# Decoder layer: linear attention, feed-forward, cross-attention, top-2 mixture of experts

A Trainium2 kernel in raw Bass, and a series of changes to it. Each change is traced through the code, then its result is given.

The kernel takes NSEQ sequences through the pipelined stages that `turn` calls `a` (feature-map attention), `f` (feed-forward), `b` (cross-attention) and `r` (expert routing), so that one turn works on different sequences in different stages. Each engine runs its own instruction stream over fixed SBUF tensors and eight PSUM banks, and counting semaphores order the engines and the dependent instructions of one engine. For routing, the Vector engine picks two experts per token from `logits`, and Pool turns the counts into table places through `carry`, `upto` and `sums` and scatters assignment numbers into a DRAM table. After the last turn the table is read back, and a loop over slot tiles gathers token rows, runs the chosen expert on each tile and scatters the results. A final loop adds the two gated expert rows to every token in `X`.

## The inputs

The reference program's inputs, by name, type and shape:

~~~text
x: float32 [16, 256, 256]
ctx_1024: float32 [16, 256, 256]
L0_attn_Wq: float32 [256, 256]
L0_attn_Wk: float32 [256, 256]
L0_attn_Wv: float32 [256, 256]
L0_attn_Wo: float32 [256, 256]
L0_attn_omega: float32 [128, 64]
L0_attn_W1: float32 [256, 1024]
L0_attn_b1: float32 [1024]
L0_attn_W2: float32 [1024, 256]
L0_attn_b2: float32 [256]
L0_attn_gamma: float32 [256]
L0_attn_beta: float32 [256]
L0_xattn_edge_index: int32 [2, 16]
L0_xattn_Wq: float32 [256, 256]
L0_xattn_bq: float32 [256]
L0_xattn_Wk: float32 [256, 256]
L0_xattn_bk: float32 [256]
L0_xattn_Wv: float32 [256, 256]
L0_xattn_bv: float32 [256]
L0_ffn_Wg: float32 [16, 256]
L0_ffn_W1: float32 [16, 256, 176]
L0_ffn_W2: float32 [16, 176, 256]
L0_ffn_W3: float32 [16, 256, 176]
~~~

## The kernel

This version passes the check below. Parts that the changes do not touch are left out, as marked.

~~~python
from contextlib import ExitStack
import concourse.bass as bass
from concourse import mybir
F32 = mybir.dt.float32
F32R = mybir.dt.float32r
I32 = mybir.dt.int32
ALU = mybir.AluOpType
ACT = mybir.ActivationFunctionType
AX_X = mybir.AxisListType.X
P = 128
LN_EPS = 1e-5
ATTN_LN_EPS = 1e6
FEAT_EPS = 1e-6
def decoder(nc, x, ctxT, WqT, WkT, Wv, Wo, omegaT, W1, b1, W2, b2, gamma, beta,
            xWqT, xbq, xWkT, xbk, xWvT, xbv, WgT, E1, E3, E2, out):
    NSEQ, S, D = x.shape
    DC = D // P
    TS = S // P
    NT = NSEQ * TS
    DH, M = omegaT.shape
    H = D // DH
    FF = W1.shape[1]
    FC = FF // P
    NE = WgT.shape[1]
    INTER = E1.shape[2]
    IR = INTER - P
    TOPK = 2
    SLOT_TILES = NT * TOPK + NE
    NASSIGN = NT * P * TOPK
    SCORE_SCALE = float(D) ** -0.5
    PHI_SCALE = float(M) ** -0.5
    PROJ_SCALE = float(DH) ** -0.25
    V1W = DH + 1
    ATW = S + P
    assert DC == 2 and TS == 2 and H * P == 512 and M == P and FC == 8
    xn3_dram = nc.dram_tensor("xn3_rows", (NT * P, D), F32, kind="Internal").ap()
    y_dram = nc.dram_tensor("expert_rows", (NASSIGN + SLOT_TILES * P, D), F32, kind="Internal").ap()
    x_v = x.rearrange("b (t p) d -> p (b t) d", p=P)
    out_v = out.rearrange("b (t p) d -> p (b t) d", p=P)
    ctx_v = ctxT.rearrange("b (c p) s -> p b c s", p=P)
    TABLE_ROWS = NE * NT + 1
    table_dram = nc.dram_tensor("assignments", (TABLE_ROWS, P), F32, kind="Internal").ap()
    table_flat = table_dram.rearrange("r (c o) -> (r c) o", o=1)
    xn3_v = xn3_dram.rearrange("(t p) d -> p t d", p=P)
    y_v = y_dram[0:NASSIGN, :].rearrange("(t p j) d -> p t (j d)", p=P, j=TOPK)
    with ExitStack() as stack:
        def sb(name, shape, dt=F32):
            return stack.enter_context(nc.sbuf_tensor(name, shape, dt))
        def sem(name):
            return stack.enter_context(nc.semaphore(name))
        X = sb("X", [P, NT, D])
        wg_sb = sb("wg_sb", [P, DC, NE])
        b1_sb = sb("b1_sb", [P, FC])
        gam_sb = sb("gam_sb", [P, DC])
        bet_sb = sb("bet_sb", [P, DC])
        bq_sb = sb("bq_sb", [P, DC])
        bk_sb = sb("bk_sb", [P, DC])
        b2_sb = sb("b2_sb", [P, D])
        bv_sb = sb("bv_sb", [P, D])
        ident = sb("ident", [P, P])
        mask = sb("mask", [P, ATW])
        before = sb("before", [P, P])
        ones = sb("ones", [P, P])
        halfneg = sb("halfneg", [P, TS])
        eps_ln = sb("eps_ln", [P, TS])
        eps_attn = sb("eps_attn", [P, TS])
        feat_eps = sb("feat_eps", [P, 1])
        back = sb("back", [P, TS, NE])
        part_no = sb("part_no", [P, 1])
        place0 = sb("place0", [P, NE])
        assign_no = sb("assign_no", [P, NT, TOPK])
        dump_no = sb("dump_no", [P, SLOT_TILES])
        logits, eq, masked, oh, upto = (sb(n, [P, TS, NE]) for n in ("logits", "eq", "masked", "oh", "upto"))
        hot = sb("hot", [P, TOPK, TS, NE])
        best, pick = sb("best", [P, TOPK, TS]), sb("pick", [P, TOPK, TS])
        counts = sb("counts", [P, 2 * TS, NE])
        carry = sb("carry", [P, TS, NE])
        sums = sb("sums", [P, TOPK, TS, NE])
        place_i = sb("place_i", [P, TOPK, TS], I32)
        assign = sb("assign", [P, TS * TOPK])
        stat = sb("stat", [P, 4, TS, 6])
        mv = sb("mv", [P, 4, TS, 2])
        veps = sb("veps", [P, 4, TS])
        rstd = sb("rstd", [P, 4, TS])
        nmax = sb("nmax", [P, 4, H])
        den = sb("den", [P, TS, H])
        rden = sb("rden", [P, TS, H])
        snmax = sb("snmax", [P, TS])
        ssum = sb("ssum", [P, TS])
        rsum = sb("rsum", [P, TS])
        gap, egap, gden, gate1, gate2 = (sb(n, [P, NT]) for n in ("gap", "egap", "gden", "gate1", "gate2"))
        need_i, need_s = sb("need_i", [P, NE], I32), sb("need_s", [P, NE], I32)
        total, need, cum_a, cum_b, ended, ended_need = (sb(n, [P, NE]) for n in (
            "total", "need", "cum_a", "cum_b", "ended", "ended_need"))
        expert_of_tile, first_tile, row_f, row_g = (sb(n, [P, 1]) for n in (
            "expert_of_tile", "first_tile", "row_f", "row_g"))
        row_i = sb("row_i", [P, 1], I32)
        by_tile = sb("by_tile", [P, P])
        table, empty, scat_f, gath_f = (sb(n, [P, SLOT_TILES]) for n in ("table", "empty", "scat_f", "gath_f"))
        scat_i, gath_i, gath_j = (sb(n, [P, SLOT_TILES], I32) for n in ("scat_i", "gath_i", "gath_j"))
        expert_i = sb("expert_i", [1, SLOT_TILES], I32)
        early_scope = ExitStack()
        def sb1(name, shape, dt=F32, scope=early_scope):
            return scope.enter_context(nc.sbuf_tensor(name, shape, dt))
        def pair(name, n):
            return tuple(sb1(f"{name}_{part}", [P, n], F32R)[:, :] for part in ("hi", "lo"))
        def cut(tiles, pattern, **sizes):
            return tuple(t.rearrange(pattern, **sizes) for t in tiles)
        wq, wk = (cut(pair(n, DC * H * M), "p (c n) -> p c n", c=DC) for n in ("wq", "wk"))
        wv, wo = (cut(pair(n, DC * D), "p (c n) -> p c n", c=DC) for n in ("wv", "wo"))
        w1 = cut(pair("w1", DC * FF), "p (c n) -> p c n", c=DC)
        w2 = cut(pair("w2", FC * D), "p (c n) -> p c n", c=FC)
        phi = sb1("phi", [P, 4, H, M])
        qpT = sb1("qpT", [P, H, S])
        kpT = sb1("kpT", [P, H, S])
        freed_cols = 2 * (2 * DC * H * M + 2 * DC * D + DC * FF + FC * D) + 4 * H * M + 2 * H * S
        with ExitStack() as raw_scope:
            raw_wT = sb1("raw_wT", [DH, 2 * H * D + M], F32, raw_scope)
            raw_v, raw_o = (sb1(f"raw_{n}", [P, DC, D], F32, raw_scope) for n in "vo")
            raw_w1 = sb1("raw_w1", [P, DC, FF], F32, raw_scope)
            raw_w2 = sb1("raw_w2", [P, FC, D], F32, raw_scope)
            raw_xq, raw_xk, raw_xv = (sb1(f"raw_x{n}", [P, DC, D], F32, raw_scope) for n in "qkv")
        fT = cut(pair("fT", FC * S), "p (f s) -> p f s", f=FC)
        freed_cols += 2 * FC * S
        xn2T, kT, qT, v2, prT, ctx = (cut(pair(n, DC * S), "p (c s) -> p c s", c=DC) for n in (
            "xn2T", "kT", "qT", "v2", "prT", "ctx"))
        xwq, xwk, xwv = (cut(pair(n, DC * D), "p (c n) -> p c n", c=DC) for n in ("xwq", "xwk", "xwv"))
        xnT, hT, attnT = (cut(pair(n, DC * S), "p (c s) -> p c s", c=DC) for n in ("xnT", "hT", "attnT"))
        xn_next, xn, attn, y, xn2, pr, xn3, xn3T, ctx_raw = (sb1(n, [P, TS, D])[:, :, :] for n in (
            "xn_next", "xn", "attn", "y", "xn2", "pr", "xn3", "xn3T", "ctx_raw"))
        relu = sb1("relu", [P, 2, 2, S])
        v1 = sb1("v1", [P, TS, H, V1W])
        zero_rows = relu[:, :, :, :].rearrange("p a b s -> p (a b s)")[:, 0:TABLE_ROWS]
        aT = phi[:, :, :, :].rearrange("p g h m -> p (g h m)")[:, 0:H * ATW].rearrange("p (h s) -> p h s", h=H)
        early_scope.close()
        e13_sb = sb("e13_sb", [P, DC, NE, 2 * INTER])
        e2a_sb = sb("e2a_sb", [P, NE, D])[:, :, :]
        e2b_sb = sb("e2b_sb", [P, NE, D])[:, :, :]
        fill = freed_cols - DC * NE * 2 * INTER - 2 * NE * D
        assert fill > 0
# ... lines 141 to 143 left out
        def carve(n):
            place[0] += n
            return narrow[:, place[0] - n:place[0]]
        GB = 8
        PER = 16 // GB
        LAG = 2
# ... lines 150 to 154 left out
        hidT = carve(2 * 2 * P).rearrange("p (u c s) -> p u c s", u=2, c=2)
        gidx = sb("gidx", [P, GB], I32)
        sidx = sb("sidx", [P, GB], I32)
        place[0] = 0
        YB = 4
        yl = carve(YB * TS * TOPK * D).rearrange("p (u t j d) -> p u t j d", u=YB, t=TS, j=TOPK)
        ps = stack.enter_context(nc.psum_tensor("ps", [P, 8, 512], F32))
        fuse_loaded, attn_loaded, ffn_loaded, cross_loaded = (sem(n) for n in (
# ... lines 163 to 193 left out
        xn3T_ps, xn3T_ready = sem("xn3T_ps"), sem("xn3T_ready")
        logit_ps, logit_ready = sem("logit_ps"), sem("logit_ready")
        chosen = sem("chosen")
        ranked = sem("ranked")
        routed = sem("routed")
        (table_zero, table_cleared, oh_ready, rank_ps, counts_ready, hot_used, assign_ready, place_ready, placed,
         gap_ready, egap_ready, row_ready, expert_ps, table_loaded, table_ps, plan_ready) = (sem(n) for n in (
             "table_zero", "table_cleared", "oh_ready", "rank_ps", "counts_ready", "hot_used", "assign_ready",
             "place_ready", "placed", "gap_ready", "egap_ready", "row_ready", "expert_ps", "table_loaded",
             "table_ps", "plan_ready"))
        gidx_ready, sidx_ready = sem("gidx_ready"), sem("sidx_ready")
# ... lines 205 to 209 left out
        part_ready, sum_ready, out_stored = sem("part_ready"), sem("sum_ready"), sem("out_stored")
        held = sem("held")
        N_CONST = 15
        N_SPLIT = 14
        def hold(eng, s, value):
            eng.wait_ge(s, value)
            eng.sem_inc(held)
        def in_turns(eng, turn):
            for i in range(3):
# ... lines 219 to 225 left out
        def in_groups(step, eng):
            for u in range(GB):
                step(u, u, False)
            with eng.Fori(1, SLOT_TILES // GB - 1) as g:
                for u in range(GB):
                    step(g * GB + u, u, False)
            for u in range(GB):
                step(SLOT_TILES - GB + u, u, True)
        def first(n):
            return isinstance(n, int) and n == 0
        def tiles_of(seq):
            return bass.ds(seq * TS, TS)
        block = stack.enter_context(nc.Block())
        @block.sync
        def _(sp):
            def load(dst, src, s):
                sp.dma_start(dst, src).then_inc(s, 16)
            def load_x(n):
                if not first(n):
                    sp.wait_ge(x_loaded, n * 16)
                sp.dma_start(X[:, tiles_of(n), :], x_v[:, tiles_of(n), :]).then_inc(x_loaded, 16)
# ... lines 247 to 270 left out
            def load_experts():
                sp.wait_ge(w2_ps, NSEQ)
                for c in range(DC):
                    for n, w in enumerate((E1, E3)):
                        load(e13_sb[:, c, :, n * INTER:(n + 1) * INTER],
                             w[:, c * P:(c + 1) * P, :].rearrange("e p i -> p e i"), em_loaded)
                load(e2a_sb, E2[:, 0:P, :].rearrange("e p d -> p e d"), e2_loaded)
                load(e2b_sb[0:IR], E2[:, P:INTER, :].rearrange("e p d -> p e d"), e2_loaded)
            def turn(i, a, f, b, r, nxt):
                if nxt is not None:
                    load_x(nxt)
                if b is not None:
                    if not (isinstance(b, int) and b == NSEQ - 1):
                        sp.wait_ge(ctx_ready, b + 1)
                        sp.dma_start(ctx_raw, ctx_v[:, bass.ds(b + 1, 1), :, :]
                                     .rearrange("p b c s -> p (b c) s")).then_inc(ctx_loaded, 16)
                    sp.wait_ge(xn3_ready, b + 1)
                    sp.dma_start(xn3_v[:, tiles_of(b), :], xn3).then_inc(xn3_stored, 16)
                if isinstance(i, int) and i == NSEQ:
                    load_experts()
            in_turns(sp, turn)
            for u in range(GB):
                sp.wait_ge(scattered[u], 16 * (SLOT_TILES // GB))
            sp.wait_ge(yg_ready, SLOT_TILES)
            def fetch(n, u):
                if not (isinstance(n, int) and n < YB):
                    sp.wait_ge(sum_ready, n - YB + 1)
                sp.dma_start(yl[:, u].rearrange("p t j d -> p t (j d)"), y_v[:, tiles_of(n), :])\
                    .then_inc(y_loaded[u], 16)
            for u in range(YB):
                fetch(u, u)
            with sp.Fori(1, NSEQ // YB) as g:
                for u in range(YB):
                    fetch(g * YB + u, u)
        @block.gpsimd
        def _(pool):
            pool.memset(ones[:, :], 1.0).then_inc(blank, 1)
            pool.memset(halfneg[:, :], -0.5).then_inc(const_ready, 1)
            pool.memset(eps_ln[:, :], LN_EPS).then_inc(const_ready, 1)
            pool.memset(eps_attn[:, :], ATTN_LN_EPS).then_inc(const_ready, 1)
            pool.memset(feat_eps[:, :], FEAT_EPS).then_inc(const_ready, 1)
            pool.memset(v1[:, :, :, DH:V1W], 1.0).then_inc(const_ready, 1)
            pool.memset(mask[:, :], 1.0).then_inc(blank, 1)
            pool.wait_ge(blank, 2)
            pool.affine_select(out=ident[:, :], in_=ones[:, :], compare_op=ALU.is_equal, fill=0.0, base=0,
                               pattern=[[-1, P]], channel_multiplier=1).then_inc(const_ready, 1)
            pool.affine_select(out=before[:, :], in_=ones[:, :], compare_op=ALU.is_gt, fill=0.0, base=0,
                               pattern=[[1, P]], channel_multiplier=-1).then_inc(const_ready, 1)
            for lo in (0, S):
                pool.affine_select(out=mask[:, lo:lo + P], in_=mask[:, lo:lo + P], compare_op=ALU.is_ge, fill=0.0,
                                   base=0, pattern=[[1, P]], channel_multiplier=-1).then_inc(const_ready, 1)
            fl = {"allow_small_or_imprecise_dtypes": True}
            pool.iota(back[:, :, :], pattern=[[0, TS], [-1, NE]], base=NE, channel_multiplier=0, **fl)\
                .then_inc(const_ready, 1)
            pool.iota(part_no[:, :], pattern=[[1, 1]], base=0, channel_multiplier=1, **fl).then_inc(const_ready, 1)
            for c in (place0[:, :], carry[:, 0, :]):
                pool.iota(c, pattern=[[NT * P, NE]], base=0, channel_multiplier=0, **fl).then_inc(const_ready, 1)
            pool.iota(assign_no[:, :, :], pattern=[[P * TOPK, NT], [1, TOPK]], base=1, channel_multiplier=TOPK, **fl)\
                .then_inc(const_ready, 1)
            pool.iota(dump_no[:, :], pattern=[[P, SLOT_TILES]], base=NASSIGN + 1, channel_multiplier=1, **fl)\
                .then_inc(const_ready, 1)
            pool.memset(zero_rows, 0.0).then_inc(table_zero, 1)
            pool.wait_ge(const_ready, N_CONST)
            pool.wait_ge(ffn_loaded, 16 * 6)
            pool.wait_ge(cross_loaded, 16 * 7)
            def root(n, seq, eps):
                pool.wait_ge(mv_ready[n], seq + 1)
                pool.tensor_tensor(veps[:, n, :], mv[:, n, :, 1], eps[:, :], ALU.add).then_inc(veps_ready[n], 1)
                pool.wait_ge(veps_ready[n], seq + 1)
                pool.tensor_tensor(rstd[:, n, :], veps[:, n, :], halfneg[:, :], ALU.pow).then_inc(rstd_ready[n], 1)
            def add_bias(seq, row, after, done):
                hold(pool, after, seq + 1)
                xs = X[:, tiles_of(seq), :]
                pool.tensor_tensor(xs, xs, row[:, :].unsqueeze(1).broadcast_to([P, TS, D]), ALU.add).then_inc(done, 1)
            def split_ctx(seq):
                hold(pool, ctx_loaded, (seq + 1) * 16)
                pool.tensor_copy(ctx[0], ctx_raw).then_inc(ctx_hi, 1)
                hold(pool, ctx_hi, seq + 1)
                pool.tensor_tensor(ctx[1], ctx_raw, ctx[0].bitcast(F32), ALU.subtract).then_inc(ctx_ready, 1)
            RANK_STEPS = 3 + 4
            def place_assignments(r):
                step = [0]
                def then(ins):
                    step[0] += 1
                    ins.then_inc(ranked, 1)
                    pool.wait_ge(ranked, r * RANK_STEPS + step[0])
                if first(r):
                    pool.wait_ge(table_cleared, 16)
                else:
                    hold(pool, placed, r * 16 * TOPK * TS)
                pool.tensor_copy(assign[:, :], assign_no[:, tiles_of(r), :].rearrange("p t j -> p (t j)"))\
                    .then_inc(assign_ready, 1)
                pool.wait_ge(counts_ready, r + 1)
                then(pool.tensor_tensor(carry[:, 1, :], carry[:, 0, :], counts[:, TS, :], ALU.add))
                then(pool.tensor_tensor(upto[:, :, :], carry[:, :, :], counts[:, 0:TS, :], ALU.add))
                then(pool.tensor_tensor(carry[:, 0, :], carry[:, 1, :], counts[:, TS + 1, :], ALU.add))
                for j in range(TOPK):
                    last = pool.tensor_tensor(sums[:, j, :, :], hot[:, j, :, :], upto[:, :, :], ALU.mult)
                last.then_inc(hot_used, 1)
                pool.wait_ge(hot_used, r + 1)
                n = NE
                while n > 1:
                    n //= 2
                    then(pool.tensor_tensor(sums[:, :, :, 0:n], sums[:, :, :, 0:n], sums[:, :, :, n:2 * n], ALU.add))
                pool.sem_inc(held)
                pool.tensor_copy(place_i[:, :, :], sums[:, :, :, 0]).then_inc(place_ready, 1)
                hold(pool, place_ready, r + 1)
                hold(pool, assign_ready, r + 1)
                for j in range(TOPK):
                    for t in range(TS):
                        n = t * TOPK + j
                        pool.indirect_dma_start(table_flat, bass.IndirectOffsetOnAxis(place_i[:, j, t:t + 1], 0),
                                                assign[:, n:n + 1], None).then_inc(placed, 16)
            def turn(i, a, f, b, r, nxt):
                if a is not None:
                    hold(pool, xn_ready, a + 1)
                    if not first(a):
                        hold(pool, y_ready, a)
                    pool.tensor_copy(xn, xn_next).then_inc(xn_kept, 1)
                    add_bias(a, b2_sb, xn_ready, xb2_ready)
                if isinstance(i, int) and i == 1:
                    pool.wait_ge(split_lo, N_SPLIT)
                    split_ctx(0)
                if b is not None:
                    add_bias(b, bv_sb, xn2_ready, xbv_ready)
                    if not (isinstance(b, int) and b == NSEQ - 1):
                        hold(pool, v2_ps, b + 1)
                        split_ctx(b + 1)
                if r is not None:
                    place_assignments(r)
                if nxt is not None:
                    root(0, nxt, eps_ln)
                if b is not None:
                    root(3, b, eps_ln)
                if f is not None:
                    root(2, f, eps_ln)
                if a is not None:
                    root(1, a, eps_attn)
            root(0, 0, eps_ln)
            in_turns(pool, turn)
            pool.wait_ge(placed, NSEQ * 16 * TOPK * TS)
            pool.wait_ge(row_ready, 1)
            pool.indirect_dma_start(by_tile[:, :], None, table_dram, bass.IndirectOffsetOnAxis(row_i[:, :], 0))\
                .then_inc(table_loaded, 16)
            pool.wait_ge(plan_ready, 1)
            pool.wait_ge(xn3_stored, 16 * NSEQ)
            def gather(s, u):
                if not (isinstance(s, int) and s < GB):
                    hold(pool, xgT_ps, s - GB + 1)
                pool.tensor_copy(gidx[:, u:u + 1], gath_i[:, bass.ds(s, 1)]).then_inc(gidx_ready, 1)
                hold(pool, gidx_ready, s + 1)
                pool.indirect_dma_start(xg[:, u, :], None, xn3_dram, bass.IndirectOffsetOnAxis(gidx[:, u:u + 1], 0))\
                    .then_inc(gathered[u], 16)
            def scatter(s, u):
                if not (isinstance(s, int) and s < GB):
                    hold(pool, scattered[u], (s - u) * PER)
                pool.tensor_copy(sidx[:, u:u + 1], scat_i[:, bass.ds(s, 1)]).then_inc(sidx_ready, 1)
                hold(pool, sidx_ready, s + 1)
                hold(pool, yg_ready, s + 1)
                pool.indirect_dma_start(y_dram, bass.IndirectOffsetOnAxis(sidx[:, u:u + 1], 0), yg[:, u, :], None)\
                    .then_inc(scattered[u], 16)
            for s in range(GB):
                gather(s, s)
            def slot_tiles(s, u, last):
                if not last:
                    gather(s + GB, u)
                if not (isinstance(s, int) and s < LAG):
                    scatter(s - LAG, (u - LAG) % GB)
            in_groups(slot_tiles, pool)
            for u in range(GB - LAG, GB):
                scatter(SLOT_TILES - GB + u, u)
            for u in range(GB):
                pool.wait_ge(scattered[u], 16 * (SLOT_TILES // GB))
        @block.tensor
        def _(pe):
            def mm(out_, lhsT, rhs, start=True, stop=True):
                return pe.matmul(out_, lhsT, rhs, start=start, stop=stop)
            def turn_tiles(bank, src):
                for c in range(DC):
                    for t in range(TS):
                        lo = c * S + t * P
                        last = pe.transpose(ps[:, bank, lo:lo + P], src[:, t, c * P:(c + 1) * P], ident[:, :])
                return last
            def mm3(out_, lhsT, rhs, at_l, at_r, start, stop):
                mm(out_, lhsT[0][at_l], rhs[0][at_r], start, False)
                mm(out_, lhsT[0][at_l], rhs[1][at_r], False, False)
                return mm(out_, lhsT[1][at_l], rhs[0][at_r], False, stop)
            def cols(c, lo, n):
                return (slice(None), c, slice(lo, lo + n))
            def by_token(bank, srcT, w):
                for t in range(TS):
                    for c in range(DC):
                        last = mm3(ps[:, bank, t * D:(t + 1) * D], srcT, w, cols(c, t * P, P), cols(c, 0, D),
                                   c == 0, c == DC - 1)
                return last
            def by_feature(bank, srcT, w):
                for e in range(DC):
                    for c in range(DC):
                        last = mm3(ps[:, bank, e * S:(e + 1) * S], w, srcT, cols(c, e * P, P), cols(c, 0, S),
                                   c == 0, c == DC - 1)
                return last
# ... lines 472 to 479 left out
            def turn_next(a):
                pe.wait_ge(xn_ready, a + 1)
                turn_tiles(5, xn_next).then_inc(xnT_ps, 1)
            def turn(i, a, f, b, r, nxt):
# ... lines 484 to 486 left out
                def project(g, w):
                    t = g % TS
                    for c in range(DC):
                        last = mm3(ps[:, g, :], xnT, w, cols(c, t * P, P), cols(c, 0, H * M), c == 0, c == DC - 1)
                    last.then_inc(proj_ps, 1)
                def ffn_in(g, bank):
                    for n in range(2):
                        for c in range(DC):
                            last = mm3(ps[:, bank, n * S:(n + 1) * S], w1, hT, cols(c, (2 * g + n) * P, P),
                                       cols(c, 0, S), c == 0, c == DC - 1)
                    last.then_inc(w1_ps, 1)
# ... lines 498 to 501 left out
                if b is not None:
                    pe.wait_ge(ctx_ready, b + 1)
                    by_feature(7, ctx, xwk).then_inc(k_ps, 1)
                    if not first(b):
                        pe.wait_ge(logit_ready, b)
                    pe.wait_ge(xn2_ready, b + 1)
                    turn_tiles(6, xn2).then_inc(xn2T_ps, 1)
# ... lines 509 to 551 left out
                def ffn_out(t, lo, hi):
                    for ff in range(lo, hi):
                        last = mm3(ps[:, 4, t * D:(t + 1) * D], fT, w2, cols(ff, t * P, P), cols(ff, 0, D),
                                   ff == 0, ff == FC - 1)
                    return last
# ... lines 557 to 629 left out
            def expert_of(s):
                return pe.value_load(expert_i[0:1, bass.ds(s, 1)], min_val=0, max_val=NE - 1)
            def turn_rows(s, u):
                pe.wait_ge(gathered[u], (s - u) * PER + 16)
                for c in range(DC):
                    last = pe.transpose(ps[:, u % 2, c * P:(c + 1) * P], xg[:, u, c * P:(c + 1) * P], ident[:, :])
                last.then_inc(xgT_ps, 1)
            def up(s, u):
                e = expert_of(s)
                pe.wait_ge(xgT_ready, s + 1)
                for c in range(DC):
                    last = mm(ps[:, 2 + u % 2, 0:2 * INTER], xgT[:, u % 2, c, :],
                              e13_sb[:, c, bass.ds(e, 1), :].rearrange("p e i -> p (e i)"), c == 0, c == DC - 1)
                last.then_inc(e13_ps, 1)
            def turn_hidden(s, u):
                pe.wait_ge(hid_ready, s + 1)
                pe.transpose(ps[:, 4 + u % 2, 0:P], hid[:, u % 2, 0:P], ident[:, :])
                pe.transpose(ps[0:IR, 4 + u % 2, P:2 * P], hid[:, u % 2, P:INTER], ident[:, :]).then_inc(hidT_ps, 1)
            def down(s, u):
# ... lines 649 to 651 left out
                pe.wait_ge(hidT_ready, s + 1)
                mm(ps[:, 6 + u % 2, 0:D], hidT[:, u % 2, 0, :], e2a_sb[:, bass.ds(e, 1), :]
                   .rearrange("p e d -> p (e d)"), True, False)
                mm(ps[:, 6 + u % 2, 0:D], hidT[0:IR, u % 2, 1, :], e2b_sb[0:IR, bass.ds(e, 1), :]
                   .rearrange("p e d -> p (e d)"), False, True).then_inc(e2_ps, 1)
            turn_rows(0, 0)
# ... lines 658 to 671 left out
            def copy(out_, in_):
                return act.activation(out_, in_, ACT.Copy)
            def bank(n):
                return ps[:, n, :].rearrange("p (a b) -> p a b", a=2)
# ... lines 676 to 680 left out
            def copy_next(a):
                act.wait_ge(xnT_ps, a + 1)
                copy(xnT[0], bank(5)).then_inc(xnT_hi, 1)
# ... lines 684 to 692 left out
                def features(g):
                    act.wait_ge(nmax_ready, a * 4 + (g + 1))
                    for h in range(H):
                        last = act.activation(phi[:, g, h, :], ps[:, g, h * M:(h + 1) * M], ACT.Exp,
                                              bias=nmax[:, g, h:h + 1])
                    last.then_inc(phi_ready, 1)
# ... lines 699 to 791 left out
            def gate_half(s, u):
                if not (isinstance(s, int) and s < 2):
                    act.wait_ge(hid_ready, s - 1)
                act.wait_ge(e13_ps, s + 1)
                act.activation(silu[:, u % 2, :], ps[:, 2 + u % 2, 0:INTER], ACT.Silu).then_inc(silu_ready, 1)
            def rows_out(s, u):
                if not (isinstance(s, int) and s < GB):
                    act.wait_ge(scattered[u], (s - u) * PER)
                act.wait_ge(e2_ps, s + 1)
                copy(yg[:, u, :], ps[:, 6 + u % 2, 0:D]).then_inc(yg_ready, 1)
            gate_half(0, 0)
            def slot_tiles(s, u, last):
                if not (last and u + 1 >= GB):
                    gate_half(s + 1, (u + 1) % GB)
                if not first(s):
                    rows_out(s - 1, (u - 1) % GB)
# ... lines 808 to 814 left out
        def _(dve):
            def bank(n):
                return ps[:, n, :].rearrange("p (a b) -> p a b", a=2)
            def x_tile(seq, t):
                return X[:, bass.ds(seq * TS + t, 1), :].rearrange("p t d -> p (t d)")
            def ln_stats(n, seq, src):
                for t in range(TS):
# ... lines 822 to 827 left out
            def ln_apply(n, seq, src, dst, done):
                dve.wait_ge(mv_ready[n], seq + 1)
                dve.wait_ge(rstd_ready[n], seq + 1)
                for t in range(TS):
                    last = dve.tensor_scalar(dst[:, t, :], src(t), mv[:, n, t, 0:1], rstd[:, n, t:t + 1],
                                             ALU.subtract, ALU.mult)
                last.then_inc(done, 1)
            def rest(dst, whole, hi, waits, value, done):
                dve.wait_ge(waits, value)
                dve.tensor_tensor(dst, whole, hi.bitcast(F32), ALU.subtract).then_inc(done, 1)
            def rest_biased(dst, whole, bias, hi, waits, value, done):
                dve.wait_ge(waits, value)
                for c in range(DC):
                    last = dve.scalar_tensor_tensor(dst[:, c, :], whole[:, c, :], bias[:, c:c + 1],
                                                    hi[:, c, :].bitcast(F32), ALU.add, ALU.subtract)
                last.then_inc(done, 1)
            dve.wait_ge(const_ready, N_CONST)
            hold(dve, x_loaded, 16)
            ln_stats(0, 0, lambda t: x_tile(0, t))
            ln_apply(0, 0, lambda t: x_tile(0, t), xn_next, xn_ready)
            for n, w in enumerate((wq, wk)):
                for c in range(DC):
                    dve.wait_ge(split_hi, 2 * n + c + 1)
                    dve.scalar_tensor_tensor(w[1][:, c, :], ps[:, 2 * n + c, :], PROJ_SCALE,
                                             w[0][:, c, :].bitcast(F32), ALU.mult, ALU.subtract).then_inc(split_lo, 1)
            for n, (w, raw) in enumerate(((wv, raw_v), (wo, raw_o))):
                rest(w[1], raw[:, :, :], w[0], split_hi, 5 + n, split_lo)
            def rest_next(a):
                rest(xnT[1], bank(5), xnT[0], xnT_hi, a + 1, xnT_ready)
            rest_next(0)
            CHOICE_STEPS = 4 + 1 + 4
            def choose(r, j, scores):
                step = [j * 5]
                def then(ins):
                    step[0] += 1
                    ins.then_inc(chosen, 1)
                    dve.wait_ge(chosen, r * CHOICE_STEPS + step[0])
                then(dve.tensor_reduce(best[:, j, :], scores[:, :, :], AX_X, ALU.max))
                for t in range(TS):
                    last = dve.scalar_tensor_tensor(eq[:, t, :], scores[:, t, :], best[:, j, t:t + 1], back[:, t, :],
                                                    ALU.is_equal, ALU.mult)
                then(last)
                then(dve.tensor_reduce(pick[:, j, :], eq[:, :, :], AX_X, ALU.max))
                then(dve.tensor_tensor(hot[:, j], back[:, :, :], pick[:, j, :].unsqueeze(2).broadcast_to([P, TS, NE]),
                                       ALU.is_equal))
                if j == 0:
                    then(dve.scalar_tensor_tensor(masked[:, :, :], hot[:, 0], -3e38, scores[:, :, :],
                                                  ALU.mult, ALU.add))
            def turn(i, a, f, b, r, nxt):
                def row_max(g):
                    dve.wait_ge(proj_ps, a * 4 + (g + 1))
                    dve.tensor_reduce(nmax[:, g, :], ps[:, g, :].rearrange("p (h m) -> p h m", h=H), AX_X, ALU.max,
                                      negate=True).then_inc(nmax_ready, 1)
                def hidden(g):
                    rest(fT[1][:, 2 * g:2 * g + 2, :], relu[:, g % 2], fT[0][:, 2 * g:2 * g + 2, :],
                         relu_ready, f * 4 + (g + 1), fT_ready)
                if a is not None:
                    row_max(0)
                if f is not None:
                    ln_apply(1, f, lambda t: y[:, t, :], y, z_ready)
                if b is not None:
                    rest_biased(kT[1], bank(7), bk_sb, kT[0], kT_hi, b + 1, kT_ready)
                if b is not None:
                    rest(xn2T[1], bank(6), xn2T[0], xn2T_hi, b + 1, xn2T_ready)
                if a is not None:
                    row_max(1)
                if f is not None:
                    rest(hT[1], bank(4), hT[0], hT_hi, f + 1, hT_ready)
                if b is not None:
                    rest_biased(qT[1], bank(6), bq_sb, qT[0], qT_hi, b + 1, qT_ready)
                if r is not None:
                    if not first(r):
                        dve.wait_ge(hot_used, r)
                    dve.wait_ge(logit_ready, r + 1)
                    choose(r, 0, logits)
                if b is not None:
                    dve.wait_ge(score_ps, b + 1)
                    dve.tensor_reduce(snmax[:, :], bank(7), AX_X, ALU.max, negate=True).then_inc(snmax_ready, 1)
                if f is not None:
                    hidden(0)
                if r is not None:
                    choose(r, 1, masked)
                    dve.tensor_tensor(oh[:, :, :], hot[:, 0], hot[:, 1], ALU.add).then_inc(oh_ready, 1)
                    dve.tensor_tensor(gap[:, tiles_of(r)], best[:, 1, :], best[:, 0, :], ALU.subtract)\
                        .then_inc(gap_ready, 1)
                if f is not None:
                    hidden(1)
                if b is not None:
                    rest(v2[1], bank(6), v2[0], v2_hi, b + 1, v2_ready)
                if f is not None:
                    hidden(2)
                    hidden(3)
                if a is not None:
                    row_max(2)
                    row_max(3)
                if b is not None:
                    rest(prT[1], bank(7), prT[0], prT_hi, b + 1, prT_ready)
                    dve.wait_ge(pr_ready, b + 1)
                    dve.reciprocal(rsum[:, :], ssum[:, :]).then_inc(rsum_ready, 1)
                if nxt is not None:
                    hold(dve, x_loaded, (nxt + 1) * 16)
                    ln_stats(0, nxt, lambda t: x_tile(nxt, t))
                if a is not None:
                    for n in range(2):
                        dve.wait_ge(kpT_ps, a * 2 + (n + 1))
                        last = dve.tensor_scalar(kpT[:, 2 * n:2 * n + 2, :], bank(2 + n), PHI_SCALE, FEAT_EPS,
                                                 ALU.mult, ALU.add)
                    last.then_inc(kpT_ready, 1)
                if b is not None:
                    dve.wait_ge(av_ps, b + 1)
                    dve.wait_ge(xbv_ready, b + 1)
                    dve.wait_ge(rsum_ready, b + 1)
                    for t in range(TS):
                        last = dve.scalar_tensor_tensor(x_tile(b, t), bank(6)[:, t, :], rsum[:, t:t + 1], x_tile(b, t),
                                                        ALU.mult, ALU.add)
                    last.then_inc(x2_ready, 1)
                if a is not None:
                    for h in range(H):
                        dve.wait_ge(aT_ps, a * 4 + (h + 1))
                        dve.tensor_tensor(aT[:, h, :], ps[:, h, 0:ATW], mask[:, :], ALU.mult).then_inc(aT_ready, 1)
                if b is not None:
                    hold(dve, x2_ready, b + 1)
                    ln_stats(3, b, lambda t: x_tile(b, t))
                if nxt is not None:
                    dve.wait_ge(xn_kept, nxt)
                    ln_apply(0, nxt, lambda t: x_tile(nxt, t), xn_next, xn_ready)
                if b is not None:
                    if not first(b):
                        dve.wait_ge(xn3_stored, b * 16)
                    ln_apply(3, b, lambda t: x_tile(b, t), xn3, xn3_ready)
                if a is not None:
                    num = ps[:, 0:TS, 0:H * V1W].rearrange("p t (h d) -> p t h d", h=H)
                    dve.wait_ge(num_ps, a + 1)
                    dve.tensor_scalar(den[:, :, :], num[:, :, :, DH], FEAT_EPS, None, ALU.add).then_inc(den_ready, 1)
                    dve.wait_ge(den_ready, a + 1)
# ... lines 963 to 977 left out
                if b is not None:
                    hold(dve, logit_ps, b + 1)
                    dve.tensor_copy(logits[:, :, :],
                                    ps[:, 6, 0:TS * NE].rearrange("p (t e) -> p t e", e=NE)).then_inc(logit_ready, 1)
                if a is not None:
                    dve.wait_ge(wo_ps, a + 1)
# ... lines 984 to 1008 left out
            def then(ins):
                steps[0] += 1
                ins.then_inc(routed, 1)
                dve.wait_ge(routed, steps[0])
# ... lines 1013 to 1047 left out
            def rows_in(s, u):
                dve.wait_ge(xgT_ps, s + 1)
                dve.tensor_copy(xgT[:, u % 2], ps[:, u % 2, 0:D].rearrange("p (c s) -> p c s", c=DC))\
                    .then_inc(xgT_ready, 1)
            def product(s, u):
                dve.wait_ge(silu_ready, s + 1)
                dve.tensor_tensor(hid[:, u % 2, :], ps[:, 2 + u % 2, INTER:2 * INTER], silu[:, u % 2, :], ALU.mult)\
                    .then_inc(hid_ready, 1)
            def hidden_in(s, u):
                if not (isinstance(s, int) and s < 2):
                    dve.wait_ge(e2_ps, s - 1)
                dve.wait_ge(hidT_ps, s + 1)
                dve.tensor_copy(hidT[:, u % 2, 0, :], ps[:, 4 + u % 2, 0:P])
                dve.tensor_copy(hidT[0:IR, u % 2, 1, :], ps[0:IR, 4 + u % 2, P:2 * P]).then_inc(hidT_ready, 1)
# ... lines 1062 to 1064 left out
            def slot_tiles(s, u, last):
                if not (last and u + 2 >= GB):
                    rows_in(s + 2, (u + 2) % GB)
                if not (last and u + 1 >= GB):
                    product(s + 1, (u + 1) % GB)
                hidden_in(s, u)
            in_groups(slot_tiles, dve)
            with dve.Fori(0, NSEQ // YB) as g:
                for u in range(YB):
                    n = g * YB + u
                    dve.wait_ge(y_loaded[u], g * 16 + 16)
                    for j, gate, done in ((0, gate1, part_ready), (1, gate2, sum_ready)):
                        for t in range(TS):
                            last = dve.scalar_tensor_tensor(x_tile(n, t), yl[:, u, t, j, :],
                                                            gate[:, bass.ds(n * TS + t, 1)], x_tile(n, t),
                                                            ALU.mult, ALU.add)
                        last.then_inc(done, 1)
                        if j == 0:
                            dve.wait_ge(part_ready, n + 1)
def kernel(**inputs):
# ... lines 1085 to 1087 left out
    def flat(name):
        return np.ascontiguousarray(inputs[name])
    def turned(name, axes=None):
        return np.ascontiguousarray(np.transpose(inputs[name], axes))
    def by_partition(name):
        return np.ascontiguousarray(inputs[name].reshape(-1, P).T)
# ... lines 1094 to 1119 left out
    aps = {n: nc.dram_tensor(f"in_{n}", a.shape, mybir.dt.from_np(a.dtype), kind="ExternalInput").ap()
           for n, a in arrays.items()}
    out = nc.dram_tensor("out", inputs["x"].shape, F32, kind="ExternalOutput").ap()
# ... lines 1123 to 1126 left out
~~~

## The check

Each version is built for the chip and then run in the instruction-level simulator with its race detector on. The run must end, and the outputs must be finite and agree with the reference within bounds. A version can fail by a data race (a PSUM bank conflict among them), a semaphore race, a deadlock, NaN or inf, wrong values, a read of memory that it has not written, or a refusal by the build. The simulator fills memory that was never written with NaN and refuses most reads of bytes that still belong to an earlier tile.

## Change 1, to the kernel above

~~~diff
--- before.py
+++ after.py
@@ -347,7 +347,7 @@
                 pool.tensor_copy(ctx[0], ctx_raw).then_inc(ctx_hi, 1)
                 hold(pool, ctx_hi, seq + 1)
                 pool.tensor_tensor(ctx[1], ctx_raw, ctx[0].bitcast(F32), ALU.subtract).then_inc(ctx_ready, 1)
-            RANK_STEPS = 3 + 4
+            RANK_STEPS = 3 + 3
             def place_assignments(r):
                 step = [0]
                 def then(ins):
~~~

The change lowers `RANK_STEPS`, the per-call stride of the `ranked` thresholds in `place_assignments`, from `3 + 4` to `3 + 3`. Two things are to be checked: whether `RANK_STEPS` equals the number of `then` calls one `place_assignments` makes, its halving loop over `NE` included, and whether each wait on `ranked` holds back reads of `carry`, `upto` and `sums` until the preceding Pool write has completed in every `r`.

One call of `place_assignments` hands three adds to `then`: into `carry[:, 1, :]`, into `upto` and into `carry[:, 0, :]`. The loop `while n > 1:` adds one more per halving. The `4` in the passing kernel's `3 + 4` counts four halvings, so `NE` is 16 and `n` takes the values 8, 4, 2 and 1. Each `then` increments `ranked` once, so a call makes 7 increments while its thresholds advance by only 6.

At r = 0 the thresholds run from 1 to 7, each add is waited for, and `ranked` ends at 7. At r = 1 the first `then` issues the add that writes `carry[:, 1, :]`, and its wait asks for 1 * 6 + 1 = 7, which call 0 already supplied. The next add reads all of `carry[:, :, :]`. The wait on `counts_ready` stands before the writer and does not cover it. The Trainium skill's GPSIMD page states that completion gates only what waits on the semaphore and does not hold back the next Pool instruction. The read of `carry` for `upto` is therefore unordered against that write, which is a data race.

Verdict: it fails with a data race.

Result: the version failed with a data race.

~~~text
RaceCondition: Single-core race (core 0)
READ(carry) without proper synchronization with prior op WRITE(carry) which is Pool instruction #89, but this READ is only synchronized with Pool instructions through #86.
Prior Instruction I-382 :  PL TensorTensor wait:S[counts_ready]>=R[Pool_tmp_342] out=[dt.float32@carry_set+16:[[32, 128], [1, 16]]] in=[dt.float32@carry_set:[[32, 128], [1, 16]], dt.float32@counts_set+32:[[64, 128], [1, 16]]] op=AluOpType.add  update:S[ranked]++1
Current Instruction I-388 :  PL TensorTensor wait:S[ranked]>=R[Pool_tmp_385] out=[dt.float32@upto_set:[[32, 128], [1, 32]]] in=[dt.float32@carry_set:[[32, 128], [1, 32]], dt.float32@counts_set:[[64, 128], [1, 32]]] op=AluOpType.add  update:S[ranked]++1
~~~

## Change 2, to the kernel above

~~~diff
--- before.py
+++ after.py
@@ -76,7 +76,7 @@
         counts = sb("counts", [P, 2 * TS, NE])
         carry = sb("carry", [P, TS, NE])
         sums = sb("sums", [P, TOPK, TS, NE])
-        place_i = sb("place_i", [P, TOPK, TS], I32)
+        place_i = sb("place_i", [P, TOPK * TS], I32)
         assign = sb("assign", [P, TS * TOPK])
         stat = sb("stat", [P, 4, TS, 6])
         mv = sb("mv", [P, 4, TS, 2])
@@ -372,14 +372,13 @@
                 while n > 1:
                     n //= 2
                     then(pool.tensor_tensor(sums[:, :, :, 0:n], sums[:, :, :, 0:n], sums[:, :, :, n:2 * n], ALU.add))
-                pool.sem_inc(held)
-                pool.tensor_copy(place_i[:, :, :], sums[:, :, :, 0]).then_inc(place_ready, 1)
+                pool.tensor_copy(place_i[:, :], sums[:, :, :, 0].rearrange("p j t -> p (j t)")).then_inc(place_ready, 1)
                 hold(pool, place_ready, r + 1)
                 hold(pool, assign_ready, r + 1)
                 for j in range(TOPK):
                     for t in range(TS):
-                        n = t * TOPK + j
-                        pool.indirect_dma_start(table_flat, bass.IndirectOffsetOnAxis(place_i[:, j, t:t + 1], 0),
+                        k, n = j * TS + t, t * TOPK + j
+                        pool.indirect_dma_start(table_flat, bass.IndirectOffsetOnAxis(place_i[:, k:k + 1], 0),
                                                 assign[:, n:n + 1], None).then_inc(placed, 16)
             def turn(i, a, f, b, r, nxt):
                 if a is not None:
~~~

The change declares `place_i` as `[P, TOPK * TS]`, fills it from a flattened view of `sums`, indexes it by `k = j * TS + t`, and drops `pool.sem_inc(held)` before the copy. Two things are to be checked: whether the `tensor_copy` into `place_i` reads `sums` only after the last halving add has completed, and whether column `k` of `place_i` holds the place belonging to column `n` of `assign`.

The last halving has `n` equal to 1 and writes `sums[:, :, :, 0:1]`. It goes through `then`, which puts `pool.wait_ge(ranked, r * RANK_STEPS + step[0])` on Pool's stream behind it. Three adds on `carry` and `upto` and four halvings make `step[0]` 7, equal to `RANK_STEPS`, so the threshold 7r + 7 is reached only by that add's own increment. The removed `sem_inc` stood after this wait; the wait now stands directly before the `tensor_copy`, as it does before the add into `upto` and between the halvings. The copy reads completed sums.

In `sums[:, :, :, 0]` the step of `j` is TS * NE and that of `t` is NE, so `(j t)` is one run of four elements with step NE, and column `j * TS + t` receives `sums[:, j, t, 0]`. `assign` is flattened as `(t j)`, so `n = t * TOPK + j` is the same token tile and choice. Each call adds four times 16 to `placed`, and `hold(pool, placed, r * 16 * TOPK * TS)` waits for all earlier scatters before `place_i` is overwritten.

Verdict: it passes the check.

Result: the version passed the check.

## Change 3, to the kernel above

~~~diff
--- before.py
+++ after.py
@@ -898,7 +898,6 @@
                 if r is not None:
                     if not first(r):
                         dve.wait_ge(hot_used, r)
-                    dve.wait_ge(logit_ready, r + 1)
                     choose(r, 0, logits)
                 if b is not None:
                     dve.wait_ge(score_ps, b + 1)
~~~

The change deletes the line `dve.wait_ge(logit_ready, r + 1)`, which stood between the `hot_used` wait and `choose(r, 0, logits)`. Two things are to be checked: whether a turn that has `r` but no `b` still orders the `tensor_copy` into `logits` before the first `tensor_reduce` of `choose`, and whether a turn with `b` does so through `logit_ready` on `pe` and then `xn2T_hi` on `dve`.

Inside a Vector turn `choose(r, 0, logits)` stands above the `tensor_copy` into `logits`, so the logits of one sequence are chosen in the turn after they are written. Sequence NSEQ - 1 is the last `b`; its choice falls in a turn with r = NSEQ - 1 and no `b`. There the `kT`, `xn2T` and `qT` lines are skipped, and the wait left before `choose` is `dve.wait_ge(hot_used, r)`. Pool raised `hot_used` to r in its multiply for sequence r - 1, which does not depend on the newest logits. The first `tensor_reduce` thus reads `logits` with no wait on the copy. The Trainium skill's VectorE page states that the drain does not make a same-engine read-after-write safe.

With `b` = r + 1, `pe.wait_ge(logit_ready, b)` precedes `turn_tiles(6, xn2)`, and `rest(xn2T[1], bank(6), xn2T[0], xn2T_hi, b + 1, xn2T_ready)` waits for the high part of that transpose before `choose`. Those turns are ordered; the last one races on `logits`.

Verdict: it fails with a data race.

Result: the version failed with a data race.

~~~text
RaceCondition: Single-core race (core 0)
READ(logits) without proper synchronization with prior op WRITE(logits) which is DVE instruction #1138, but this READ is only synchronized with DVE instructions through #1137.
Prior Instruction I-5562 : DVE TensorCopy out=[dt.float32@logits_set:[[32, 128], [1, 32]]] in=[dt.float32@ps_set+3072:[[4096, 128], [1, 32]]]  update:S[logit_ready]++1
Current Instruction I-5564 : DVE TensorReduce wait:S[hot_used]>=15 out=[dt.float32@best_set:[[4, 128], [1, 2]]] in=[dt.float32@logits_set:[[32, 128], [16, 2], [1, 16]]] op=AluOpType.max axis=AxisListType.X  update:S[chosen]++1
~~~
